# A change to a kernel

A Trainium2 kernel in raw Bass. Each change is traced through the code before it is run; then its result is given, and at the end why.

## The inputs

The reference program's inputs, by name, type and shape:

~~~text
L0_attn_x: float32 [4, 512, 128]
L0_attn_W_in: float32 [128, 512]
L0_attn_conv_w: float32 [256, 1, 4]
L0_attn_conv_b: float32 [256]
L0_attn_W_x: float32 [256, 40]
L0_attn_W_dt: float32 [8, 256]
L0_attn_b_dt: float32 [256]
L0_attn_A_log: float32 [256, 16]
L0_attn_D: float32 [256]
L0_attn_W_out: float32 [256, 128]
L0_ffn_gate_w: float32 [128, 32]
L0_ffn_gate_bias: float32 [32]
L0_ffn_shared_gate_w: float32 [128, 256]
L0_ffn_shared_down_w: float32 [128, 128]
L0_ffn_expert_gate_w: float32 [32, 128, 128]
L0_ffn_expert_down_w: float32 [32, 64, 128]
L1_attn_wq: float32 [128, 128]
L1_attn_wk: float32 [128, 128]
L1_attn_wv: float32 [128, 128]
L1_attn_wo: float32 [128, 128]
L1_attn_Aq: float32 [128, 8]
L1_attn_Bq: float32 [8, 128]
L1_attn_Av: float32 [128, 8]
L1_attn_Bv: float32 [8, 128]
L1_ffn_w_gate: int32 [384, 128]
L1_ffn_w_up: int32 [384, 128]
L1_ffn_w_down: int32 [128, 384]
~~~

## The kernel

This version passes the check below. Parts that the changes do not touch are left out, as marked.

~~~python
from contextlib import ExitStack
import numpy as np
import concourse.bass as bass
from concourse import mybir
F32 = mybir.dt.float32
BF16 = mybir.dt.bfloat16
I32 = mybir.dt.int32
U32 = mybir.dt.uint32
ALU = mybir.AluOpType
ACT = mybir.ActivationFunctionType
AX_X = mybir.AxisListType.X
P = 128
BATCH, SEQ = 4, 512
TILES = BATCH * SEQ // P
TPB = SEQ // P
HALVES = 2
STATES = 16
TAPS = 4
PAD = TAPS - 1
DT_RANK = 8
BC = 2 * STATES
PARTS = 3
EXPERTS, TOPK, EH = 32, 4, 64
PAIRS = EXPERTS // 2
SHARED = PAIRS
EPS = 1e-5
# ... lines 27 to 32 stand in the diff
HIDDEN, HID_CHUNKS = 384, 3
LORA_R, LORA_SCALE = 8, 32.0 / 8.0
QUANT = 1.0 / 127.0
N_STORES = 6
QUADS = 4
PERIODS = 16
W_SLOTS, REP_SLOTS = 4, 3
SCALE = float(DH) ** -0.5
def prepare(nc, D, T, ctx):
    sb = lambda n, s, d=F32: ctx.enter_context(nc.sbuf_tensor(n, s, d))
    sem = lambda n: ctx.enter_context(nc.semaphore(n))
    bank = ctx.enter_context(nc.psum_tensor("bank0", [P, 8, 512], F32))
    XI, RES, BCB, Z = 0, 2, 5, 6
    TURN, LOGITS = 4, 5
    logits = bank[:, LOGITS, :]
    COMB = 4
    stats = sb("stats", [P, TILES, 6])
    mean_var = sb("mean_var", [P, TILES, 2])
# ... lines 51 to 70 left out
    LOW = BC
# ... lines 72 to 78 left out
    early_du = sb("du", [P, BATCH - 1, HALVES, SEQ])
    early_delta = sb("delta", [P, BATCH - 1, HALVES, SEQ])
    delta = [early_delta[:, b] for b in range(BATCH - 1)] + [T["last_delta"][:]]
    du = [early_du[:, b] for b in range(BATCH - 1)] + [T["last_du"][:]]
    zpos = du
    xtm, xnP, A = T["xtm"], T["xnP"], T["A"]
    u, sres, low = T["u"], T["sres"], T["low"]
    x_in = [sem(f"x_in{g}") for g in range(BATCH)]
    ident_in, small_in, win_in, proj_in = sem("ident_in"), sem("small_in"), sem("win_in"), sem("proj_in")
    eps_set, pads_set, a_ready, a_neg, tap_ready = (sem(n) for n in ("eps_set", "pads_set", "a_ready", "a_neg", "tap_ready"))
# ... lines 89 to 92 left out
    xi_ready, res_ready, u_ready, sres_ready, low_kept, low_ready, z_ready = (sem(n) for n in (
        "xi_ready", "res_ready", "u_ready", "sres_ready", "low_kept", "low_ready", "z_ready"))
    conv_step, conv_ready, conv0_ready, u0_ready = (sem(n) for n in ("conv_step", "conv_ready", "conv0_ready",
                                                                     "u0_ready"))
    abs_done, expz_done, softlog_ready, zpos_done, delta_ready, skip_ready = (
        sem(n) for n in ("abs_done", "expz_done", "softlog_ready", "zpos_done", "delta_ready", "skip_ready"))
    du_ready = sem("du_ready")
    c_out, comb_out, delta_out, du_out = T["c_out"], T["comb_out"], T["delta_out"], T["du_out"]
# ... lines 101 to 105 left out
    n_small, n_proj = len(small), len(proj)
    block = ctx.enter_context(nc.Block())
    @block.sync
    def _(sp):
# ... lines 110 to 112 left out
        sp.dma_start(T["ident"][:], D["ident"]).then_inc(ident_in, 16)
        load_x(1)
        sp.dma_start(W_in[:], D["W_in"]).then_inc(win_in, 16)
        sp.dma_start(taps[:], D["taps"]).then_inc(win_in, 16)
        load_x(2)
        load_x(3)
        for dst, name in proj:
            sp.dma_start(dst, D[name]).then_inc(proj_in, 16)
        for dst, src in T["expert_loads"]:
            sp.dma_start(dst, src).then_inc(T["experts_in"], 16)
        def store_c(b):
            sp.wait_ge(low_kept, b + 1)
            sp.dma_start(T["c_dram"][b], low[STATES:BC, b, :]).then_inc(c_out[min(b, 1)], 16)
        def store_scan(b):
            sp.wait_ge(delta_ready, b + 1)
            sp.dma_start(T["delta_dram"][b].rearrange("k p t -> p k t"), delta[b]).then_inc(delta_out[b], 16)
            sp.wait_ge(du_ready, b + 1)
            sp.dma_start(T["du_dram"][b].rearrange("k p t -> p k t"), du[b]).then_inc(du_out[b], 16)
        for dst, src in T["w1_loads"]:
            sp.dma_start(dst, src).then_inc(T["w1_in"], 16)
        store_c(0)
        sp.wait_ge(c_out[0], 16)
# ... lines 135 to 156 stand in the diff
            sp.wait_ge(delta_out[b], 16)
            sp.wait_ge(du_out[b], 16)
    @block.gpsimd
    def _(pool):
        nc.gpsimd.memset(eps[:], EPS).then_inc(eps_set, 1)
        nc.gpsimd.memset(xnP[:, :, 0:PAD], 0.0).then_inc(pads_set, 1)
        for dst, name in small:
            pool.dma_start(dst[:], D[name]).then_inc(small_in, 16)
        pool.wait_ge(proj_in, 16 * n_proj)
        pool.wait_ge(ident_in, 16)
        for k in range(HALVES):
            nc.gpsimd.tensor_tensor(T["skip_diag"][:, k, :], T["ident"][:], skip[:, k:k + 1].to_broadcast([P, P]),
                                    ALU.mult).then_inc(skip_ready, 1)
        pool.wait_ge(skip_ready, HALVES)
    @block.scalar
    def _(act):
# ... lines 173 to 181 left out
        def gates(b):
            act.wait_ge(conv0_ready, b + 1)
            nc.scalar.activation(u[:, b, 0, :], bank[:, XI, :], ACT.Silu, bias=conv_b[:, 0:1]).then_inc(u0_ready, 1)
            act.wait_ge(res_ready, b + 1)
            nc.scalar.activation(sres[:, b], bank[:, RES:RES + 2, :], ACT.Silu).then_inc(sres_ready, 1)
            act.wait_ge(conv_ready, b + 1)
            nc.scalar.activation(u[:, b, 1, :], conv[:], ACT.Silu, bias=conv_b[:, 1:2]).then_inc(u_ready, 1)
        def low_rank(b):
            act.wait_ge(low_ready, b + 1)
            nc.scalar.copy(low[:, b, :], bank[0:LOW + DT_RANK, BCB, :]).then_inc(low_kept, 1)
        def absolute(b):
            act.wait_ge(z_ready, b + 1)
            for k in range(HALVES):
                ins = nc.scalar.activation(delta[b][:, k, :], bank[:, Z + k, :], ACT.Abs, bias=b_dt[:, k:k + 1])
            ins.then_inc(abs_done, 1)
        def exponential(b):
            act.wait_ge(abs_done, b + 1)
            nc.scalar.activation(delta[b], delta[b], ACT.Exp, scale=-1.0).then_inc(expz_done, 1)
        def logarithm(b):
            act.wait_ge(expz_done, b + 1)
            nc.scalar.activation(delta[b], delta[b], ACT.Ln, bias=1.0).then_inc(softlog_ready, 1)
# ... lines 203 to 210 left out
        act.wait_ge(proj_in, 16 * n_proj)
        gates(0)
        act.wait_ge(logits_ready, 1)
# ... lines 214 to 238 stand in the diff
        def statistics(b):
            dve.wait_ge(x_in[b], 16)
            for n in range(b * TPB, (b + 1) * TPB):
# ... lines 242 to 245 left out
        def normalise(b):
# ... lines 247 to 250 left out
            for n in range(b * TPB, (b + 1) * TPB):
                last = nc.vector.tensor_scalar(xn[:, n, :], xtm[:, n, :], mean_var[:, n, 0:1], rstd[:, n:n + 1],
                                               ALU.subtract, ALU.mult)
            last.then_inc(xn_ready, 1)
# ... lines 255 to 264 left out
        def convolve(b):
            dve.wait_ge(xi_ready, b + 1)
            if not isinstance(b, int) or b > 0:
                dve.wait_ge(u_ready, b)
            xi = bank[:, XI + 1, :]
            nc.vector.tensor_scalar(conv[:], xi, tap_columns[:, TAPS - 1:TAPS], None, ALU.mult).then_inc(conv_step, 1)
            for back in range(1, TAPS):
                dve.wait_ge(conv_step, b * (TAPS - 1) + back)
                tap = TAPS - 1 - back
                nc.vector.scalar_tensor_tensor(
                    out=conv[:, back:], in0=xi[:, 0:SEQ - back], scalar=tap_columns[:, tap:tap + 1],
                    in1=conv[:, back:], op0=ALU.mult, op1=ALU.add
                ).then_inc(conv_step if back < TAPS - 1 else conv_ready, 1)
        def positive(b):
            dve.wait_ge(abs_done, b + 1)
            for k in range(HALVES):
                ins = nc.vector.tensor_scalar(zpos[b][:, k, :], bank[:, Z + k, :], b_dt[:, k:k + 1], 0.0,
                                              ALU.add, ALU.max)
            ins.then_inc(zpos_done, 1)
        dve.wait_ge(proj_in, 16 * n_proj)
        convolve(0)
        dve.wait_ge(small_in, 16 * n_small)
        dve.wait_ge(scores_ready, 1)
        bias = gate_bias[:].unsqueeze(1).to_broadcast([P, TILES, EXPERTS])
        nc.vector.tensor_tensor(biased[:], scores[:], bias, ALU.add).then_inc(route, 1)
# ... lines 290 to 299 left out
        iota_b = iota[:].unsqueeze(1).to_broadcast([P, TILES, EXPERTS])
        step = 2
        for k in range(TOPK):
            chosen = top_f[:, :, k:k + 1].to_broadcast([P, TILES, EXPERTS])
# ... lines 304 to 306 left out
            if k > 0:
                nc.vector.tensor_tensor(hit[:, 0], hit[:, 0], hit[:, 1], ALU.add).then_inc(route, 1)
                step += 1
# ... lines 310 to 315 stand in the diff
        dve.wait_ge(route, step + 2)
        nc.vector.reciprocal(winv[:], wsum[:]).then_inc(route, 1)
        dve.wait_ge(route, step + 3)
        by_batch = lambda t: t.rearrange("p (b n) e -> p b n e", n=TPB)
# ... lines 320 to 343 stand in the diff
        def turn(b):
            pe.wait_ge(xn_ready, b + 1)
            for n in range(TPB):
                last = nc.tensor.transpose(bank[:, TURN + b, n * P:(n + 1) * P], xn[:, b * TPB + n, :], T["ident"][:])
            last.then_inc(turned, 1)
        def in_proj(b, first):
            if not first:
                pe.wait_ge(conv_ready, b)
            nc.tensor.matmul(bank[:, XI + 1, :], W_in[:, P:2 * P], xnP[:, b, PAD:], start=True, stop=True
# ... lines 353 to 355 left out
            for tap in range(TAPS):
                mm = nc.tensor.matmul(bank[:, XI, :], W_tap[:, tap, :], xnP[:, b, tap:tap + SEQ],
                                      start=(tap == 0), stop=(tap == TAPS - 1))
            mm.then_inc(conv0_ready, 1)
            if not first:
                pe.wait_ge(sres_ready, b)
            for k in range(HALVES):
                mm = nc.tensor.matmul(bank[:, RES + k, :], W_in[:, (2 + k) * P:(3 + k) * P], xnP[:, b, PAD:],
                                      start=True, stop=True)
            mm.then_inc(res_ready, 1)
        def b_and_c(b, first):
# ... lines 367 to 369 left out
            for k in range(HALVES):
                mm = nc.tensor.matmul(bank[0:LOW + DT_RANK, BCB, :], W_x[:, k, :], u[:, b, k, :],
                                      start=(k == 0), stop=(k == 1))
            mm.then_inc(low_ready, 1)
        def z(b):
# ... lines 375 to 377 left out
            for k in range(HALVES):
                mm = nc.tensor.matmul(bank[:, Z + k, :], W_dt[LOW:, k * P:(k + 1) * P], low[LOW:, b, :],
# ... lines 380 to 392 left out
        for n in range(TILES):
            cols = slice(PAD + (n % TPB) * P, PAD + (n % TPB + 1) * P)
            last = nc.tensor.matmul(logits[:, n * EXPERTS:(n + 1) * EXPERTS], xnP[:, n // TPB, cols], gate_w[:],
# ... lines 396 to 406 left out
        for n in range(TPB):
            last = nc.tensor.transpose(bank[:, COMB, n * P:(n + 1) * P], comb[:, n, :, :].rearrange("p b e -> p (b e)"), T["ident"][:])
        last.then_inc(comb_turned, 1)
# ... lines 410 to 412 left out
def load_c(sp, T, b, q):
    src = T["c_dram"][b, 4 * q:4 * q + 4, :].unsqueeze(0).to_broadcast([32, 4, SEQ])
    sp.dma_start(T["c_rep"][:, q, :], src).then_inc(T["c_in"][q], 16)
def load_weights(sp, T, n):
    e = n // PERIODS * EXPERTS + n % PERIODS * 2
    src = T["comb_dram"][e:e + 2, :].unsqueeze(0).to_broadcast([EH, 2, SEQ])
    sp.dma_start(T["w_rep"][:, n % W_SLOTS, :], src).then_inc(T["w_in"][n % W_SLOTS], 16)
def rep_of(n):
    return n // 8 * 2 + n % 2
def load_rows(sp, T, r, name):
    b, half, gp, slot = r // 4, r // 2 % 2, r % 2, r % REP_SLOTS
    for g in range(2):
        rows = T[name + "_dram"][b, half, 64 * gp + 32 * g:64 * gp + 32 * g + 32, :]
        sp.dma_start(T[name + "_rep"][:, slot, g, :], rows.unsqueeze(1).to_broadcast([32, 4, SEQ])
                     ).then_inc(T[name + "_in"][slot], 16)
def mix(nc, T, ctx):
    sb = lambda n, s, d=F32: ctx.enter_context(nc.sbuf_tensor(n, s, d))
    sem = lambda n: ctx.enter_context(nc.semaphore(n))
    bank = ctx.enter_context(nc.psum_tensor("bank1", [P, 8, 512], F32))
    DBU, SUM, B_BANK, V_BANK, O_BANK, G_BANK = 0, 2, 3, 4, 5, 6
    xnP, A, u, sres, low = T["xnP"], T["A"], T["u"], T["sres"], T["low"]
    delta_rep, du_rep, c_rep, w_rep = T["delta_rep"], T["du_rep"], T["c_rep"], T["w_rep"]
    N, M = PERIODS, PERIODS + 1
    NN, NX = BATCH * PERIODS, BATCH * HALVES
    A_SLOTS, C_SLOTS, G_SLOTS = 6, 4, 5
    dA = sb("dA", [P, A_SLOTS, 2, SEQ])
    h = sb("h", [P, 2, 2, SEQ])
    hC = sb("hC", [P, C_SLOTS, 2, SEQ])
# ... lines 441 to 444 left out
    B_ready, g_ready, v_ready, down_done, sums_done = (sem(n) for n in (
        "B_ready", "g_ready", "v_ready", "down_done", "sums_done"))
# ... lines 447 to 452 stand in the diff
    def last_period(r):
        return r // 2 * 8 + 6 + r % 2
    @block.sync
    def _(sp):
        def next_delta(r):
            if REP_SLOTS <= r < 4 * BATCH:
                sp.wait_ge(dA_ready, last_period(r - REP_SLOTS) + 1)
                load_rows(sp, T, r, "delta")
        def next_du(r):
            if REP_SLOTS <= r < 4 * BATCH:
                sp.wait_ge(dBu_done, last_period(r - REP_SLOTS) + 1)
# ... lines 464 to 466 left out
        for n in range(1, NN):
            if n == N:
                sp.wait_ge(T["delta_out"][BATCH - 1], 16)
                sp.wait_ge(T["du_out"][BATCH - 1], 16)
# ... lines 471 to 485 left out
    def _(pe):
# ... lines 487 to 512 left out
        def down(x):
# ... lines 514 to 516 left out
            if i < SHARED:
                pe.wait_ge(weighted_done, b * N + i + 1)
                src = weighted[:, i % 2, :]
            else:
                pe.wait_ge(hidden_done, x + 1)
                src = hidden_shared[:]
            w = T["down"][:, i, :] if i < SHARED else T["shared_down"][:]
            nc.tensor.matmul(bank[:, O_BANK, :], w, src, start=(i == 0), stop=(i == SHARED)).then_inc(down_done, 1)
        def sums(m):
            if m < 0:
                return
            x, q = m // QUADS, m % QUADS
            if q == 0:
                if x > 0:
# ... lines 531 to 537 stand in the diff
            mm.then_inc(sums_done, 1)
        spread_b(0)
# ... lines 540 to 543 left out
        for n in range(NN):
            b, i, x = n // N, n % N, unit(n)
            if n == NN - 1:
# ... lines 547 to 565 left out
                    down(x - 2)
            if n % 4 == 2:
# ... lines 568 to 577 stand in the diff
            if n >= NN:
                return
            r = rep_of(n)
            act.wait_ge(T["delta_in"][r % REP_SLOTS], 32 * (r // REP_SLOTS + 1))
            if n >= A_SLOTS:
                act.wait_ge(scan_done, n - A_SLOTS + 1)
            for g in range(2):
                scale = A[:, n // 8 % 2, n % 8 // 2, 2 * (n % 2) + g:2 * (n % 2) + g + 1]
                ins = nc.scalar.activation(dA[:, n % A_SLOTS, g, g:], delta_rep[:, r % REP_SLOTS, g, g:], ACT.Exp,
                                           scale=scale)
            ins.then_inc(dA_ready, 1)
        def silu(x):
# ... lines 590 to 594 left out
            nc.scalar.activation(silu_g[:, x % G_SLOTS, :], bank[:, G_BANK + x % 2, :], ACT.Silu).then_inc(silu_ready, 1)
        def keep_y(x):
            act.wait_ge(sums_done, QUADS * (x + 1))
            nc.scalar.copy(u[:, x // 2, x % 2, :], bank[:, SUM, :]).then_inc(y_kept, 1)
        def keep_out(b):
            act.wait_ge(down_done, M * (b + 1))
            nc.scalar.copy(xnP[:, b, PAD:], bank[:, O_BANK, :]).then_inc(out_kept, 1)
# ... lines 602 to 605 left out
        for n in range(NN):
# ... lines 607 to 620 left out
                    silu(x + 5)
            if n % 8 == 1 and n > 1:
# ... lines 623 to 629 stand in the diff
    def _(dve):
        def expert_hidden(x):
            b, i = x // M, x % M
            dve.wait_ge(v_ready, x + 1)
            dve.wait_ge(silu_ready, x + 1)
# ... lines 635 to 642 left out
            nc.vector.tensor_tensor(dst, silu_g[:, x % G_SLOTS, :], bank[:, V_BANK, :], ALU.mult).then_inc(hidden_done, 1)
# ... lines 644 to 646 left out
        for n in range(NN):
# ... lines 648 to 650 left out
            if n > 0:
                dve.wait_ge(scan_done, n)
            spread = bank[:, B_BANK, :].unsqueeze(1).to_broadcast([P, 2, SEQ])
            nc.vector.tensor_tensor(bank[:, DBU:DBU + 2, :], du_rep[:, r % REP_SLOTS], spread, ALU.mult
                                    ).then_inc(dBu_done, 1)
            if i == 0 and n > 0:
                expert_hidden(x - 1)
            if n == NN - 1:
                expert_hidden(x)
            dve.wait_ge(dBu_done, n + 1)
            dve.wait_ge(dA_ready, n + 1)
            if n >= 2:
                dve.wait_ge(hC_done, n - 1)
# ... lines 664 to 669 stand in the diff
            pool.wait_ge(y_kept, x + 1)
            y = u[:, x // 2, x % 2, :]
# ... lines 672 to 683 stand in the diff
                pool.wait_ge(down_done, unit(n - 2) + 1)
            nc.gpsimd.tensor_tensor(weighted[:, i % 2, :], hidden[:, i % 2, :], w_rep[:, n % W_SLOTS, :],
# ... lines 686 to 693 stand in the diff
        src = T[name][b].rearrange("h r c t -> h (r c) t")
        src = src[GH * g:GH * (g + 1)].rearrange("h r t -> r h t")
        sp.dma_start(rows[QK0:QK1, g, :, :], src).then_inc(T["stack_in"][g], 16)
def layer1(nc, D, T, out, ctx):
# ... lines 698 to 705 stand in the diff
    C, NX = HID_CHUNKS, BATCH * HID_CHUNKS
    NQ = TPB
    PCOLS = sum(SEQ - j * P for j in range(NQ))
    first = [sum(SEQ - i * P for i in range(j)) for j in range(NQ + 1)]
    G, NT = GROUPS, BATCH * GROUPS
    v_all = sb("v_all", [P, TILES, P])
    v_aug = sb("v_aug", [P, 2, TPB, GH, 32])
    q_rows, k_rows, q_free = T["q_rows"], T["k_rows"], T["q_free"]
    qk_parts = sb("qk_parts", [P, 2, 2, PARTS, SEQ], BF16)
    mixed = sb("mixed", [P, 2, SEQ])
    w_int = sb("w_int", [P, 3, HIDDEN], I32)
    w_ffn = sb("w_ffn", [P, 3, HIDDEN])
# ... lines 718 to 733 left out
    negmax = sb("negmax", [P, NQ, GH])
    negrest = sb("negrest", [P, NQ, GH])
    neg_parts = sb("neg_parts", [P, 2, NQ, PARTS, GH], BF16)
    neg_t = sb("neg_t", [PARTS * GH, 2, SEQ], BF16)
    probs = sb("probs", [P, 2, GH, PCOLS])
    avT = sb("avT", [P, SEQ])
    inv_sum = sb("inv_sum", [P, NQ, GH])
    att = sb("att", [P, NQ, P])
    attT = sb("attT", [P, SEQ])
    result = sb("result", [P, NQ, P])
# ... lines 744 to 751 stand in the diff
        "hg_ready", "hv_ready", "silu1_ready", "hid_done", "down_ready", "x2_done"))
    rot_ready, rope_done, v_ready, v_kept, turn_step = (sem(n) for n in (
        "rot_ready", "rope_done", "v1_ready", "v_kept", "turn_step"))
    parts_ready = [sem(f"parts_ready{k}") for k in range(2)]
    parts_out = [sem(f"parts_out{b}") for b in range(BATCH)]
    stack_in = T["stack_in"]
    m_in = [sem(f"m_in{k}") for k in range(2)]
    s1_ready, max_done, neg_step, neg_ready, m_turned, neg_t_ready = (sem(n) for n in (
        "s1_ready", "max_done", "neg_step", "neg_ready", "m_turned", "neg_t_ready"))
    v_set, s2a_ready, s2b_ready, p_a, p_b, av_done, avT_ready, av_turned, inv_done, att_done = (sem(n) for n in (
        "v_set", "s2a_ready", "s2b_ready", "p_a", "p_b", "av_done", "avT_ready", "av_turned", "inv_done", "att_done"))
    att_turned, attT_ready, o_ready, result_ready, result_out = (sem(n) for n in (
        "att_turned", "attT_ready", "o_ready", "result_ready", "result_out"))
    chunks = ([(0, (0, 1, 2, 3)), (1, (0, 1)), (1, (2, 3))] + [(i, (hl,)) for i in (2, 3) for hl in range(GH)])
    NCH = len(chunks)
    EARLY = 2 * NCH
    out_dram = out.rearrange("b (n p) c -> b p n c", p=P)
    block = ctx.enter_context(nc.Block())
    def s1_bank(n):
        return S1 + (n % 2 if n < EARLY else (n - EARLY) % S1_BANKS)
    def s1_before(n):
        for k in range(n - 1, -1, -1):
            if s1_bank(k) == s1_bank(n):
# ... lines 775 to 786 stand in the diff
    def _(sp):
        sp.dma_start(cos[:], D["cos"]).then_inc(table_in, 16)
        sp.dma_start(sin[:], D["sin"]).then_inc(table_in, 16)
        sp.dma_start(w_int[:], D["w_ffn"]).then_inc(wint_in, 16)
        sp.dma_start(w_o[:], D["wo"]).then_inc(wo_in, 16)
        def store_parts(b):
# ... lines 793 to 797 left out
            for c, part, n in ((0, 0, 3), (3, 1, 2), (5, 2, 1)):
                dst = T["k_stack"][b, :, :, c:c + n, :].rearrange("h r c t -> (h r) c t")
                src = qk_parts[:, b % 2, 1, part:part + 1, :].to_broadcast([P, n, SEQ])
                sp.dma_start(dst, src).then_inc(parts_out[b], 16)
        def place_max(t):
            sp.wait_ge(neg_t_ready, t + 1)
            for rows in (q_rows, q_free):
                sp.dma_start(rows[QK1:QK2, t % G, :, :], neg_t[:, t % 2, :]).then_inc(m_in[t % 2], 16)
        def store(b):
            sp.wait_ge(result_ready, b + 1)
# ... lines 808 to 815 stand in the diff
            load_stack(sp, T, t)
        store_parts(1)
# ... lines 818 to 820 left out
        for s in range(NT + 2):
            t = s + 3
            if G <= t < NT:
                if t % G == 0:
                    sp.wait_ge(parts_out[t // G], 16 * N_STORES)
                sp.wait_ge(s2b_ready, s * GH)
# ... lines 827 to 833 left out
    def _(pool):
# ... lines 835 to 839 left out
        def split(b, k):
            x, rest = rot_c[:, k, :], rot_s[:, k, :]
            hi, mid, low = (qk_parts[:, b % 2, k, m, :] for m in range(PARTS))
# ... lines 843 to 855 left out
        def split_max(t):
# ... lines 857 to 863 left out
            hi, mid, low = (neg_parts[:, t % 2, :, j, :] for j in range(PARTS))
# ... lines 865 to 891 left out
        pool.wait_ge(v_set, NT)
    @block.tensor
# ... lines 894 to 902 stand in the diff
                pe.wait_ge(x1_ready, b)
            for n in range(TPB):
                mm = nc.tensor.transpose(bank[:, MIXED, n * P:(n + 1) * P], mixed[:, b % 2, n * P:(n + 1) * P],
                                         ident[:])
            mm.then_inc(mixed_turned, 1)
        def turn_xn(b):
# ... lines 909 to 913 left out
            for n in range(TPB):
                mm = nc.tensor.transpose(bank[:, XN[b % 2], n * P:(n + 1) * P], u[:, b, 0, n * P:(n + 1) * P], ident[:])
            mm.then_inc(turned, 1)
        def rotated(b, k):
            if b >= BATCH:
                return
# ... lines 920 to 926 stand in the diff
                mm = nc.tensor.matmul(bank[:, ROT_BANK + j, :], w[:], xnT[:, b, :], start=True, stop=True)
            mm.then_inc(rot_ready, 1)
        def gate(x):
            if x >= NX:
# ... lines 931 to 935 left out
            else:
                pe.wait_ge(silu_ready, x)
            nc.tensor.matmul(bank[:, HG_BANK, :], w_ffn[:, 0, m * P:(m + 1) * P], xnT[:, b, :],
# ... lines 939 to 947 stand in the diff
        def value(b):
            if b == 0:
                pe.wait_ge(mixed_ready, BATCH)
            else:
                pe.wait_ge(x2_done, b)
            for n in range(TPB):
                mm = nc.tensor.matmul(bank[:, VAL_BANK, n * P:(n + 1) * P], xnT[:, b, n * P:(n + 1) * P], w_v[:],
                                      start=True, stop=True)
            mm.then_inc(v_ready, 1)
        def down(b):
            pe.wait_ge(hid_done, (b + 1) * C)
            pe.wait_ge(v_kept, b + 1)
            for n in range(TPB):
                for m in range(C):
                    mm = nc.tensor.matmul(bank[:, X_BANK, n * P:(n + 1) * P], hid[:, m, n * P:(n + 1) * P],
                                          w_ffn[:, 2, m * P:(m + 1) * P], start=(m == 0), stop=(m == C - 1))
            mm.then_inc(down_ready, 1)
        def max_chunk(t, n):
            if t >= NT:
                return
            if n == 0:
                pe.wait_ge(stack_in[t % G], 48 * (t // G + 1))
# ... lines 970 to 982 left out
            for s, hl in enumerate(heads):
                for rows, lo, hi in ((q_free, 0, i * P), (q_rows, i * P, width)):
                    if lo < hi:
                        mm = nc.tensor.matmul(dst[:, s * width + lo:s * width + hi],
# ... lines 987 to 989 left out
        def early(b, k):
            for n in early_chunks(b, k):
                max_chunk(n // NCH, n % NCH)
        def turn_max(t):
# ... lines 994 to 1002 left out
            if t > G and t % G == 2:
                pe.wait_ge(attT_ready, t // G)
            for i in range(NQ):
                src = neg_parts[:, t % 2, i].rearrange("p j h -> p (j h)")
                mm = nc.tensor.matmul(bank[0:PARTS * GH, M_BANK, i * P:(i + 1) * P], src, identb[:],
                                      start=True, stop=True)
            mm.then_inc(m_turned, 1)
        def scores(t, hl, half):
            if t >= NT:
                return
            h = t * GH + hl
            if hl == 0 and half == 0:
                pe.wait_ge(m_in[t % 2], 32 * (t // 2 + 1))
            if h > 0:
                pe.wait_ge((p_a, p_b)[half], h)
# ... lines 1018 to 1024 stand in the diff
                    if lo < hi:
                        mm = nc.tensor.matmul(bank[:, S2 + min(j, 2), at + lo - j * P:at + hi - j * P],
                                              k_rows[0:QK2, t % G, hl, j * P:(j + 1) * P],
                                              rows[0:QK2, t % G, hl, lo:hi], start=True, stop=True)
            mm.then_inc((s2a_ready, s2b_ready)[half], 1)
        def values(t, tiles):
            if not 0 <= t < NT:
                return
            if tiles[0] == 0:
                pe.wait_ge(v_set, t + 1)
# ... lines 1035 to 1041 stand in the diff
                    mm = nc.tensor.matmul(bank[32 * hl:32 * hl + 32, AV_BANK, j * P:SEQ], v_aug[:, t % 2, j, hl, :],
                                          probs[:, t % 2, hl, first[j]:first[j + 1]],
                                          start=(j == 0), stop=(j == NQ - 1))
            if tiles[-1] == NQ - 1:
                mm.then_inc(av_done, 1)
        def turn_values(t):
# ... lines 1048 to 1053 left out
            if t >= G and t % G == 0:
                pe.wait_ge(result_ready, t // G)
            for n in range(NQ):
                mm = nc.tensor.transpose(bank[:, T_BANK, n * P:(n + 1) * P], avT[:, n * P:(n + 1) * P], ident[:])
            mm.then_inc(av_turned, 1)
        def turn_att(b):
            pe.wait_ge(att_done, b * G + G)
            pe.wait_ge(neg_t_ready, min((b + 1) * G + 2, NT))
            for n in range(NQ):
                mm = nc.tensor.transpose(bank[:, M_BANK, n * P:(n + 1) * P], att[:, n, :], ident[:])
            mm.then_inc(att_turned, 1)
        def project(b):
            pe.wait_ge(attT_ready, b + 1)
            pe.wait_ge(neg_t_ready, min((b + 1) * G + 3, NT))
            for n in range(NQ):
                mm = nc.tensor.matmul(bank[:, T_BANK, n * P:(n + 1) * P], attT[:, n * P:(n + 1) * P], w_o[:],
                                      start=True, stop=True)
            mm.then_inc(o_ready, 1)
        pe.wait_ge(T["w1_in"], 16 * T["n_w1"])
        for k in range(2):
# ... lines 1074 to 1085 stand in the diff
        up(0)
        turn_xn(1)
        turn_mixed(2)
# ... lines 1089 to 1095 left out
        turn_mixed(3)
        down(0)
        gate(3)
        up(3)
        rotated(1, 0)
        value(1)
# ... lines 1102 to 1114 stand in the diff
            rotated(b, 0)
            up(C * b)
            early(b, 0)
            gate(C * b + 1)
            early(b, 1)
# ... lines 1120 to 1122 left out
            early(b, 2)
# ... lines 1124 to 1254 left out
            keep_values(s - 1)
            exps(s, 3, 0)
            exps(s, 3, 1)
# ... lines 1258 to 1267 stand in the diff
            xs = xtm[:, b * TPB:(b + 1) * TPB, :]
            nc.vector.tensor_tensor(xs, xs, bank[:, MIXED, :].rearrange("p (n c) -> p n c", c=P),
                                    ALU.add).then_inc(x1_ready, 1)
            dve.wait_ge(x1_ready, b + 1)
# ... lines 1272 to 1286 left out
        def lora_weights():
            dve.wait_ge(lora_ready, 1)
            for w, k in ((w_q, 0), (w_v, 1)):
                nc.vector.scalar_tensor_tensor(out=w[:], in0=bank[:, LORA, k * P:(k + 1) * P], scalar=LORA_SCALE,
                                               in1=w[:], op0=ALU.mult, op1=ALU.add).then_inc(w_ready, 1)
            dve.wait_ge(w_ready, 2)
            for w, ws in ((w_q, w_qs), (w_k, w_ks)):
                nc.vector.tensor_copy(ws[:, 0::2], w[:, 1::2]).then_inc(w_ready, 1)
                nc.vector.tensor_copy(ws[:, 1::2], w[:, 0::2]).then_inc(w_ready, 1)
# ... lines 1296 to 1318 left out
        def reduce_chunk(t, n):
# ... lines 1320 to 1325 left out
            src = bank[:, s1_bank(done), 0:len(heads) * width].rearrange("p (h k) -> p h k", k=width)
            if n == 0 and t >= 2:
                dve.wait_ge(neg_step, 4 * (t - 2) + 1)
            nc.vector.reduce_max(rowmax[:, t % 2, i, heads[0]:heads[-1] + 1], src, AX_X).then_inc(max_done, 1)
        def early(b, k):
            for n in early_chunks(b, k):
                reduce_chunk(n // NCH, n % NCH)
        def normalise(t):
# ... lines 1334 to 1337 left out
            src = bank[:, T_BANK, :].rearrange("p (n h d) -> p n h d", n=NQ, h=GH)
            nc.vector.reciprocal(inv_sum[:], src[:, :, :, DH]).then_inc(inv_done, 1)
            dve.wait_ge(inv_done, t + 1)
            if g == 0 and t > 0:
                dve.wait_ge(att_turned, t // G)
            dst = att[:, :, g * GH * DH:(g + 1) * GH * DH].rearrange("p n (h d) -> p n h d", h=GH)
            nc.vector.tensor_tensor(dst, src[:, :, :, 0:DH], inv_sum[:].unsqueeze(3).to_broadcast([P, NQ, GH, DH]),
                                    ALU.mult).then_inc(att_done, 1)
        def finish(b):
            dve.wait_ge(o_ready, b + 1)
            if b > 0:
                dve.wait_ge(result_out, 16 * b)
# ... lines 1350 to 1358 stand in the diff
        statistics(1)
        mix_outputs(3)
# ... lines 1361 to 1369 left out
        add_ffn(0)
        normalise_input(3)
# ... lines 1372 to 1383 stand in the diff
            hidden(C * b)
            early(b, 0)
            early(b, 1)
            early(b, 2)
            rope(b, 1)
            hidden(C * b + 1)
            early(b, 3)
            early(b, 4)
            hidden(C * b + 2)
            early(b, 5)
# ... lines 1394 to 1396 left out
        for s in range(NT + 2):
# ... lines 1398 to 1403 left out
            if done is not None:
                finish(done)
            for n in range(8, NCH):
                reduce_chunk(s + 2, n)
        dve.wait_ge(result_ready, BATCH)
def program(nc, D, out):
    with ExitStack() as ctx:
        T = {}
        def tensors(stack, table):
            for name, (shape, dt) in table.items():
                T[name] = stack.enter_context(nc.sbuf_tensor(name, shape, dt))
        tensors(ctx, {
            "xtm": ([P, TILES, P], F32), "ident": ([P, P], F32), "identb": ([P, P], BF16),
            "u": ([P, BATCH, HALVES, SEQ], F32), "xnP": ([P, BATCH, PAD + SEQ], F32),
            "w_out": ([P, HALVES, P], F32), "w_q": ([P, P], F32), "w_k": ([P, P], F32), "w_v": ([P, P], F32),
            "lora_a": ([LORA_R, 2, P], F32), "lora_b": ([LORA_R, 2, P], F32)})
        T["w1_loads"] = [(T["lora_a"][:, 0, :], D["Aq_t"]), (T["lora_a"][:, 1, :], D["Av_t"]),
                         (T["lora_b"][:, 0, :], D["Bq"]), (T["lora_b"][:, 1, :], D["Bv"]),
                         (T["w_q"][:], D["wq"]), (T["w_k"][:], D["wk"]), (T["w_v"][:], D["wv"])]
        T["n_w1"] = len(T["w1_loads"])
        T["w1_in"] = ctx.enter_context(nc.semaphore("w1_in"))
        T["experts_in"] = ctx.enter_context(nc.semaphore("experts_in"))
        with ExitStack() as layer0:
# ... lines 1427 to 1443 left out
            T["comb_out"] = layer0.enter_context(nc.semaphore("comb_out"))
# ... lines 1445 to 1456 left out
def kernel(**inputs):
# ... lines 1458 to 1462 left out
    I = {k: np.asarray(v) for k, v in inputs.items()}
# ... lines 1464 to 1475 left out
    theta = (np.arange(SEQ, dtype=np.float32)[:, None]
             / np.float32(10000.0) ** (np.arange(0, DH, 2, dtype=np.float32) / DH)[None, :])
    spread = lambda t: np.tile(np.repeat(t.T, 2, axis=0), (HEADS, 1))
    sign = np.tile(np.array([-1, 1], np.float32), P // 2)[:, None]
    row, at = np.arange(QK0)[:, None], (np.arange(SEQ) % P)[None, :]
    k_mask = np.where(at == 2 * row, 2.0 ** -48, np.where(at == 2 * row + 1, 2.0 ** 48, 0.0))
    q_mask = np.where(at < 2 * row, -2.0 ** 78, np.where(at == 2 * row, -2.0 ** -18, 0.0))
    ffn = np.stack([I["L1_ffn_w_gate"].T, I["L1_ffn_w_up"].T,
# ... lines 1484 to 1491 stand in the diff
        "taps": np.broadcast_to(I["L0_attn_conv_w"][0:P, 0, :].T[None], (P, TAPS, P)),
        "conv_b": halves(I["L0_attn_conv_b"]), "tap_columns": I["L0_attn_conv_w"][P:, 0, :],
        "W_x": np.concatenate([w_x[:, :, DT_RANK:], w_x[:, :, 0:DT_RANK]], axis=2), "W_dt": I["L0_attn_W_dt"],
        "b_dt": halves(I["L0_attn_b_dt"]), "a_log": packed(I["L0_attn_A_log"]), "D": halves(I["L0_attn_D"]),
        "W_out": halves(I["L0_attn_W_out"]), "gate_w": I["L0_ffn_gate_w"],
        "gate_bias": np.broadcast_to(I["L0_ffn_gate_bias"][None, :], (P, EXPERTS)),
# ... lines 1498 to 1500 left out
        "ident": ident, "identb": ident.astype(bf16), "sel_b": sel_b.reshape(STATES, QUADS, P), "sel_sum": sel_sum,
# ... lines 1502 to 1504 left out
    feed, D = {}, {}
    for name, a in arrays.items():
        a = np.ascontiguousarray(a)
        feed["in_" + name] = a
        D[name] = nc.dram_tensor("in_" + name, a.shape, mb.dt.from_np(a.dtype), kind="ExternalInput").ap()
# ... lines 1510 to 1513 left out
~~~

## The check

Each version is built for the chip and then run in the instruction-level simulator with its race detector on. The run must end, and the outputs must be finite and agree with the reference within bounds. A version can fail by a data race, a semaphore race, a deadlock, NaN or inf, wrong values, a read of memory that it has not written, or a refusal by the build. The simulator fills memory that was never written with NaN and refuses most reads of bytes that still belong to an earlier tile. The race detector takes semaphore waits and drains, with what follows from them, as order. Queue order serves between TensorE's matmuls and transposes, except in the row-tile case below; on another engine it does not order a compute instruction's write after an earlier compute instruction's read, whatever the distance. It also counts as data races, when nothing orders them, two engines on one PSUM bank and 32-partition quadrant, reads included; two matmuls from different row tiles of one tiling mode into one bank and quadrant; and two Pool instructions in which different Q7 cores both read or both write the same 16 partitions, the cores being counted from each operand's start partition. A wait on an engine's compute instruction covers its earlier compute instructions. Most reads of SBUF or PSUM bytes last written under another tensor's name are refused, padding included.

## Change 1, to the kernel above

~~~diff
--- before.py
+++ after.py
@@ -27,6 +27,7 @@
 HEADS, DH = 16, 8
 GROUPS, GH = 4, 4
 COMBOS = 6
+MAMBA = (3, 6, 4, 5)
 QK0 = 64
 QK1 = QK0 + COMBOS * DH
 QK2 = QK1 + PARTS
@@ -135,22 +136,21 @@
         for q in range(QUADS):
             load_c(sp, T, 0, q)
         store_c(1)
+        store_scan(0)
+        sp.wait_ge(delta_out[0], 16)
+        sp.wait_ge(du_out[0], 16)
+        for r in range(2):
+            load_rows(sp, T, r, "delta")
+            load_rows(sp, T, r, "du")
         store_c(2)
         sp.wait_ge(comb_ready, 1)
         sp.dma_start(T["comb_dram"], combT[:]).then_inc(comb_out, 16)
         sp.wait_ge(comb_out, 16)
         for n in range(W_SLOTS):
             load_weights(sp, T, n)
-        store_scan(0)
-        sp.wait_ge(delta_out[0], 16)
-        sp.wait_ge(du_out[0], 16)
-        for r in range(2):
-            load_rows(sp, T, r, "delta")
-            load_rows(sp, T, r, "du")
-        for b in range(1, BATCH - 1):
+        store_c(BATCH - 1)
+        for b in range(1, BATCH):
             store_scan(b)
-        store_c(BATCH - 1)
-        store_scan(BATCH - 1)
         sp.wait_ge(T["experts_in"], 16 * len(T["expert_loads"]))
         sp.wait_ge(c_out[1], 16 * (BATCH - 1))
         for b in range(1, BATCH - 1):
@@ -214,25 +214,27 @@
         nc.scalar.activation(scores[:].rearrange("p a b -> p (a b)"), logits, ACT.Sigmoid).then_inc(scores_ready, 1)
         gates(1)
         low_rank(0)
-        for b in range(2, BATCH):
-            gates(b)
-            absolute(b - 2)
-            low_rank(b - 1)
-        L = BATCH - 1
+        gates(2)
+        absolute(0)
+        low_rank(1)
+        exponential(0)
+        act.wait_ge(small_in, 16 * n_small)
+        nc.scalar.activation(A[:], A[:], ACT.Exp).then_inc(a_ready, 1)
+        logarithm(0)
+        gates(3)
+        absolute(1)
+        low_rank(2)
         act.wait_ge(comb_turned, 1)
         nc.scalar.copy(combT[:], bank[:, COMB, :]).then_inc(comb_ready, 1)
-        for b in range(L - 1):
-            exponential(b)
-        absolute(L - 1)
-        exponential(L - 1)
-        low_rank(L)
-        act.wait_ge(small_in, 16 * n_small)
-        nc.scalar.activation(A[:], A[:], ACT.Exp).then_inc(a_ready, 1)
-        for b in range(L):
-            logarithm(b)
-        absolute(L)
-        exponential(L)
-        logarithm(L)
+        exponential(1)
+        absolute(2)
+        low_rank(3)
+        exponential(2)
+        logarithm(1)
+        logarithm(2)
+        absolute(3)
+        exponential(3)
+        logarithm(3)
         act.wait_ge(comb_ready, 1)
     @block.vector
     def _(dve):
@@ -310,6 +312,13 @@
                 dve.wait_ge(route, step)
         convolve(2)
         positive(0)
+        def finish(b):
+            dve.wait_ge(zpos_done, b + 1)
+            dve.wait_ge(softlog_ready, b + 1)
+            nc.vector.tensor_tensor(delta[b], zpos[b], delta[b], ALU.add).then_inc(delta_ready, 1)
+            dve.wait_ge(delta_ready, b + 1)
+            dve.wait_ge(u_ready, b + 1)
+            nc.vector.tensor_tensor(du[b], delta[b], u[:, b], ALU.mult).then_inc(du_ready, 1)
         nc.vector.tensor_tensor(scores[:], scores[:], hit[:, 0], ALU.mult).then_inc(route, 1)
         dve.wait_ge(route, step + 1)
         nc.vector.reduce_sum(wsum[:], scores[:], AX_X).then_inc(route, 1)
@@ -320,24 +329,16 @@
         nc.vector.tensor_tensor(comb[:].rearrange("p n b e -> p b n e"), by_batch(scores[:]),
                                 by_batch(winv[:].unsqueeze(2).to_broadcast([P, TILES, EXPERTS])),
                                 ALU.mult).then_inc(comb_done, 1)
-        for b in range(3, BATCH):
-            convolve(b)
-        def finish(b):
-            dve.wait_ge(softlog_ready, b + 1)
-            nc.vector.tensor_tensor(delta[b], zpos[b], delta[b], ALU.add).then_inc(delta_ready, 1)
-            dve.wait_ge(delta_ready, b + 1)
-            dve.wait_ge(u_ready, b + 1)
-            nc.vector.tensor_tensor(du[b], delta[b], u[:, b], ALU.mult).then_inc(du_ready, 1)
-        for b in range(1, BATCH - 1):
-            positive(b)
-        dve.wait_ge(zpos_done, BATCH - 1)
-        for b in range(BATCH - 1):
-            finish(b)
+        convolve(3)
+        finish(0)
+        positive(1)
         dve.wait_ge(a_ready, 1)
         nc.vector.tensor_scalar(A[:], A[:], -1.0, None, ALU.mult).then_inc(a_neg, 1)
-        positive(BATCH - 1)
-        dve.wait_ge(zpos_done, BATCH)
-        finish(BATCH - 1)
+        positive(2)
+        finish(1)
+        positive(3)
+        finish(2)
+        finish(3)
         dve.wait_ge(a_neg, 1)
     @block.tensor
     def _(pe):
@@ -447,6 +448,7 @@
     dA_ready, silu_ready, out_kept, y_kept = (sem(n) for n in ("dA_ready", "silu_ready", "out_kept", "y_kept"))
     zero_set, dBu_done, scan_done, hidden_done = (sem(n) for n in ("zero_set", "dBu_done", "scan_done", "hidden_done"))
     hC_done, weighted_done, y_done = (sem(n) for n in ("hC_done", "weighted_done", "y_done"))
+    hC_last, y_last, mamba_done = (sem(n) for n in ("hC_last", "y_last", "mamba_done"))
     block = ctx.enter_context(nc.Block())
     def unit(n):
         return n // N * M + n % N
@@ -531,7 +533,7 @@
                     pe.wait_ge(y_kept, x)
                 nc.tensor.matmul(bank[:, SUM, :], T["skip_diag"][:, x % 2, :], u[:, x // 2, x % 2, :], start=True,
                                  stop=False)
-            pe.wait_ge(hC_done, 2 * m + 2)
+            pe.wait_ge(hC_done, min(2 * m + 2, NN - 1))
             for g in range(4):
                 mm = nc.tensor.matmul(bank[32 * g:32 * g + 32, SUM, :], T["sel_sum"][:],
                                       hC[:, (2 * m + g // 2) % C_SLOTS, g % 2, :], start=False, stop=(q == QUADS - 1))
@@ -568,10 +570,21 @@
                 gate(x + 4)
             if n < NN - 1:
                 value(x + 1)
+        def mamba(b):
+            pe.wait_ge(y_done, HALVES * (b + 1))
+            for k in range(HALVES):
+                nc.tensor.matmul(bank[:, MAMBA[b], :], T["w_out"][:, k, :], u[:, b, k, :], start=(k == 0), stop=(k == 1)
+                                 ).then_inc(mamba_done, 1)
         last = BATCH * M - 1
+        pe.wait_ge(dBu_done, NN)
+        mamba(0)
+        pe.wait_ge(hC_last, 1)
         sums(NN // 2 - 1)
         for x in range(last - 2, last + 1):
             down(x)
+        pe.wait_ge(silu_ready, last)
+        mamba(1)
+        pe.wait_ge(mamba_done, 2 * HALVES)
     @block.scalar
     def _(act):
         def decay(n):
@@ -623,7 +636,6 @@
                 keep_y(n // 8 - 1)
             if i == 1 and n > 1:
                 keep_out(n // N - 1)
-        keep_y(NX - 1)
         keep_out(BATCH - 1)
         act.wait_ge(out_kept, BATCH)
     @block.vector
@@ -664,6 +676,16 @@
             nc.vector.tensor_tensor_scan(row(h[:, n % 2]), row(dA[:, n % A_SLOTS]), row(bank[:, DBU:DBU + 2, :]), 0.0,
                                          ALU.mult, ALU.add).then_inc(scan_done, 1)
             expert_hidden(x + 1 if n == NN - 1 else x)
+        last = NN - 1
+        dve.wait_ge(scan_done, NN)
+        dve.wait_ge(T["c_in"][QUADS - 1], 16 * BATCH)
+        dve.wait_ge(sums_done, (last - C_SLOTS) // 2 + 1)
+        nc.vector.tensor_tensor(hC[:, last % C_SLOTS], h[:, last % 2],
+                                c_rep[:, QUADS - 1, :].unsqueeze(1).to_broadcast([P, 2, SEQ]), ALU.mult).then_inc(hC_last, 1)
+        dve.wait_ge(sums_done, QUADS * NX)
+        nc.vector.tensor_tensor(u[:, BATCH - 1, 1, :], bank[:, SUM, :], sres[:, BATCH - 1, 1, :], ALU.mult
+                                ).then_inc(y_last, 1)
+        dve.wait_ge(y_last, 1)
     @block.gpsimd
     def _(pool):
         def gated(x):
@@ -672,12 +694,13 @@
             nc.gpsimd.tensor_tensor(y, y, sres[:, x // 2, x % 2, :], ALU.mult).then_inc(y_done, 1)
         for n in range(NN):
             b, i, q, x = n // N, n % N, n % 8 // 2, unit(n)
-            pool.wait_ge(scan_done, n + 1)
-            pool.wait_ge(T["c_in"][q], 16 * (b + 1))
-            if n >= C_SLOTS:
-                pool.wait_ge(sums_done, (n - C_SLOTS) // 2 + 1)
-            nc.gpsimd.tensor_tensor(hC[:, n % C_SLOTS], h[:, n % 2],
-                                    c_rep[:, q, :].unsqueeze(1).to_broadcast([P, 2, SEQ]), ALU.mult).then_inc(hC_done, 1)
+            if n < NN - 1:
+                pool.wait_ge(scan_done, n + 1)
+                pool.wait_ge(T["c_in"][q], 16 * (b + 1))
+                if n >= C_SLOTS:
+                    pool.wait_ge(sums_done, (n - C_SLOTS) // 2 + 1)
+                nc.gpsimd.tensor_tensor(hC[:, n % C_SLOTS], h[:, n % 2],
+                                        c_rep[:, q, :].unsqueeze(1).to_broadcast([P, 2, SEQ]), ALU.mult).then_inc(hC_done, 1)
             pool.wait_ge(hidden_done, x + 1)
             pool.wait_ge(T["w_in"][n % W_SLOTS], 16 * (n // W_SLOTS + 1))
             if n >= 2:
@@ -686,8 +709,7 @@
                                     ALU.mult).then_inc(weighted_done, 1)
             if n % 8 == 2 and n > 2:
                 gated(n // 8 - 1)
-        gated(NX - 1)
-        pool.wait_ge(y_done, NX)
+        pool.wait_ge(y_done, NX - 1)
 def load_stack(sp, T, t):
     b, g = t // GROUPS, t % GROUPS
     for rows, name in ((T["q_rows"], "q_stack"), (T["k_rows"], "k_stack"), (T["q_free"], "q_stack")):
@@ -698,8 +720,8 @@
     sb = lambda n, s, d=F32: ctx.enter_context(nc.sbuf_tensor(n, s, d))
     sem = lambda n: ctx.enter_context(nc.semaphore(n))
     bank = ctx.enter_context(nc.psum_tensor("bank2", [P, 8, 512], F32))
-    MAMBA, MIXED, XN, LORA = 3, 0, (1, 7), 7
-    HG_BANK, ROT_BANK, HV_BANK, X_BANK, VAL_BANK = 2, 3, 5, 6, 6
+    MIXED, XN, LORA = 0, (1, 7), 7
+    HG_BANK, ROT_BANK, HV_BANK, X_BANK, VAL_BANK = 2, 3, 6, 5, 5
     S1, S1_BANKS, S2, AV_BANK, M_BANK, T_BANK = 0, 3, 3, 6, 7, 7
     xtm, ident, identb, xnP, u = T["xtm"], T["ident"], T["identb"], T["xnP"], T["u"]
     w_q, w_k, w_v, lora_a, lora_b = T["w_q"], T["w_k"], T["w_v"], T["lora_a"], T["lora_b"]
@@ -744,8 +766,8 @@
     table_in, wint_in, rows_in, wo_in, eps_set, ones_set = (sem(n) for n in (
         "table_in", "wint_in", "rows_in", "wo_in", "eps1_set", "ones_set"))
     lora_ready, w_ready, w_cast = (sem(n) for n in ("lora_ready", "w_ready", "w_cast"))
-    mamba_ready, mixed_ready, mixed_turned, x1_ready = (sem(n) for n in (
-        "mamba_ready", "mixed_ready", "mixed_turned", "x1_ready"))
+    mamba_later, mixed_ready, mixed_turned, x1_ready = (sem(n) for n in (
+        "mamba_later", "mixed_ready", "mixed_turned", "x1_ready"))
     stat_done, aggr_done, std_done, rstd_done, xn_ready, turned, xnT_ready = (sem(n) for n in (
         "stat1_done", "aggr1_done", "std1_done", "rstd1_done", "xn1_ready", "turned1", "xnT1_ready"))
     hg_ready, hv_ready, silu_ready, hid_done, down_ready, x2_done = (sem(n) for n in (
@@ -775,12 +797,8 @@
                 return k
         return None
     def early_chunks(b, k):
-        if b == 1:
-            return [k - 4] if k >= 4 else []
-        if b == 0:
-            return []
-        n = 4 + 9 * (b - 2) + k
-        return [n] if k < 7 else [n, n + 1]
+        n = NCH * (b - 2) + (0, 2, 3, 4, 6, 7, 8, 9)[k]
+        return range(n, n + (2, 1, 1, 2, 1, 1, 1, 2)[k])
     def batch_of(t):
         return t // G if 0 <= t < NT and t % G == G - 1 else None
     @block.sync
@@ -808,8 +826,7 @@
             sp.dma_start(out_dram[b], result[:]).then_inc(result_out, 16)
         for rows, name, lo, hi in ((q_rows, "q_mask", 0, QK0), (k_rows, "k_mask", 0, QK0), (q_free, "no_mask", 0, QK0),
                                    (k_rows, "ones", QK1, QK2)):
-            src = D[name].unsqueeze(1).to_broadcast([hi - lo, G * GH, SEQ])
-            sp.dma_start(rows[lo:hi].rearrange("p g h t -> p (g h) t"), src).then_inc(rows_in, 16)
+            sp.dma_start(rows[lo:hi].rearrange("p g h t -> p (g h t)"), D[name]).then_inc(rows_in, 16)
         store_parts(0)
         sp.wait_ge(parts_out[0], 16 * N_STORES)
         for t in range(G):
@@ -894,9 +911,9 @@
     def _(pe):
         def mamba(b):
             for k in range(HALVES):
-                mm = nc.tensor.matmul(bank[:, MAMBA + b, :], T["w_out"][:, k, :], u[:, b, k, :],
+                mm = nc.tensor.matmul(bank[:, MAMBA[b], :], T["w_out"][:, k, :], u[:, b, k, :],
                                       start=(k == 0), stop=(k == 1))
-            mm.then_inc(mamba_ready, 1)
+            mm.then_inc(mamba_later, 1)
         def turn_mixed(b):
             pe.wait_ge(mixed_ready, b + 1)
             if b >= 1:
@@ -920,7 +937,7 @@
             pe.wait_ge(xnT_ready, b + 1)
             if b + k == 0:
                 pe.wait_ge(w_ready, 6)
-                pe.wait_ge(mixed_ready, 2)
+                pe.wait_ge(mixed_ready, 3)
             else:
                 pe.wait_ge(rope_done, 2 * (2 * b + k))
             for j, w in enumerate(((w_q, w_qs), (w_k, w_ks))[k]):
@@ -939,9 +956,7 @@
                              start=True, stop=True).then_inc(hg_ready, 1)
         def up(x):
             b, m = x // C, x % C
-            if x == 0:
-                pe.wait_ge(mixed_ready, 3)
-            else:
+            if x > 0:
                 pe.wait_ge(hid_done, x)
             nc.tensor.matmul(bank[:, HV_BANK, :], w_ffn[:, 1, m * P:(m + 1) * P], xnT[:, b, :],
                              start=True, stop=True).then_inc(hv_ready, 1)
@@ -1018,7 +1033,7 @@
             elif half == 0:
                 pe.wait_ge(rope_done, 4 * BATCH)
             else:
-                pe.wait_ge(hid_done, NX)
+                pe.wait_ge(x2_done, BATCH)
             for j in (2 * half, 2 * half + 1):
                 at = 2 * P if j == 3 else 0
                 for rows, lo, hi in ((q_rows, j * P, (j + 1) * P), (q_free, (j + 1) * P, SEQ)):
@@ -1035,7 +1050,7 @@
                 if t > 0:
                     pe.wait_ge(avT_ready, t)
                 else:
-                    pe.wait_ge(x2_done, BATCH)
+                    pe.wait_ge(hid_done, NX)
                 pe.wait_ge(p_b, (t + 1) * GH)
             for j in tiles:
                 for hl in range(GH):
@@ -1074,12 +1089,10 @@
             mm = nc.tensor.matmul(bank[:, LORA, k * P:(k + 1) * P], lora_a[:, k, :], lora_b[:, k, :],
                                   start=True, stop=True)
         mm.then_inc(lora_ready, 1)
-        mamba(0)
-        mamba(1)
         turn_mixed(0)
         mamba(2)
+        turn_mixed(1)
         mamba(3)
-        turn_mixed(1)
         turn_xn(0)
         rotated(0, 0)
         gate(0)
@@ -1102,13 +1115,9 @@
         gate(4)
         turn_xn(3)
         up(4)
-        early(1, 4)
         rotated(1, 1)
-        early(1, 5)
         gate(5)
-        early(1, 6)
         up(5)
-        early(1, 7)
         down(1)
         gate(6)
         for b in range(2, BATCH):
@@ -1258,10 +1267,10 @@
     @block.vector
     def _(dve):
         def mix_outputs(b):
-            dve.wait_ge(mamba_ready, b + 1)
             if b >= 2:
+                dve.wait_ge(mamba_later, b - 1)
                 dve.wait_ge(mixed_turned, b - 1)
-            nc.vector.tensor_tensor(mixed[:, b % 2, :], xnP[:, b, PAD:], bank[:, MAMBA + b, :],
+            nc.vector.tensor_tensor(mixed[:, b % 2, :], xnP[:, b, PAD:], bank[:, MAMBA[b], :],
                                     ALU.add).then_inc(mixed_ready, 1)
         def statistics(b):
             dve.wait_ge(mixed_turned, b + 1)
@@ -1350,9 +1359,9 @@
             nc.vector.tensor_tensor(result[:], xtm[:, b * TPB:(b + 1) * TPB, :],
                                     bank[:, T_BANK, :].rearrange("p (n c) -> p n c", c=P),
                                     ALU.add).then_inc(result_ready, 1)
-        lora_weights()
         mix_outputs(0)
         mix_outputs(1)
+        lora_weights()
         statistics(0)
         mix_outputs(2)
         normalise_input(0)
@@ -1372,12 +1381,8 @@
         hidden(3)
         rope(1, 0)
         hidden(4)
-        early(1, 4)
         rope(1, 1)
-        early(1, 5)
-        early(1, 6)
         hidden(5)
-        early(1, 7)
         add_ffn(1)
         for b in range(2, BATCH):
             rope(b, 0)
@@ -1484,8 +1489,8 @@
                     I["L1_ffn_w_down"].T.reshape(HID_CHUNKS, P, P).swapaxes(0, 1).reshape(P, HIDDEN)], axis=1)
     arrays = {
         "cos": spread(np.cos(theta)), "sin": spread(np.sin(theta)) * sign,
-        "q_mask": q_mask.astype(bf16), "k_mask": k_mask.astype(bf16), "no_mask": np.zeros((QK0, SEQ), bf16),
-        "ones": np.ones((PARTS, SEQ), bf16), "w_ffn": ffn,
+        "q_mask": np.tile(q_mask, (1, HEADS)).astype(bf16), "k_mask": np.tile(k_mask, (1, HEADS)).astype(bf16),
+        "no_mask": np.zeros((QK0, HEADS * SEQ), bf16), "ones": np.ones((PARTS, HEADS * SEQ), bf16), "w_ffn": ffn,
         "Aq_t": I["L1_attn_Aq"].T, "Av_t": I["L1_attn_Av"].T, "Bq": I["L1_attn_Bq"], "Bv": I["L1_attn_Bv"],
         "wq": I["L1_attn_wq"], "wk": I["L1_attn_wk"], "wv": I["L1_attn_wv"], "wo": I["L1_attn_wo"],
         "x": I["L0_attn_x"], "W_in": I["L0_attn_W_in"],
~~~

### Trace

1. The hunks, in order.
 - `MAMBA = (3, 6, 4, 5)` becomes global.
 - `prepare` SP: `store_scan(0)` and the row loads move ahead of `store_c(2)`.
 - `prepare` ACT: gates, exponential and logarithm are interleaved, and A's Exp moves earlier.
 - `prepare` DVE: `finish` moves up and gains a `zpos_done` wait.
 - `mix` gets semaphores `hC_last`, `y_last`, `mamba_done`. `sums` waits on `min(2 * m + 2, NN - 1)`. PE gains `mamba(0)` and `mamba(1)` into banks 3 and 6 of `bank1`.
 - `keep_y(NX - 1)` and `gated(NX - 1)` go. DVE takes the last hC product and the last gated y.
 - `layer1`: HV moves to bank 6, X and VAL to bank 5. Early chunks are only for b of 2 and 3. The masks are loaded flat. `mamba(0)` and `mamba(1)` go, and `mix_outputs` precedes `lora_weights`.

2. `prepare`, ACT and DVE: can they block each other? `gates(2)` needs `conv_ready` 3, from `convolve(2)`. `absolute(0)` releases `positive(0)`. `logarithm(0)` stands before `gates(3)` and needs only `expz_done` 1. `convolve(3)` stands before `finish(0)`, so `gates(3)` gets `conv_ready` 4. `positive(1)` waits for `abs_done` 2, which follows `gates(3)`. `positive(2)` precedes `finish(1)`, and `positive(3)` needs `abs_done` 4, after `logarithm(2)`, which needs no DVE finish. The printed chain has no cycle. PE lines 367 to 369, 375 to 377 and 380 to 392 are left out; they decide only the PE side.

3. `finish(b)` reads `zpos[b]` and `delta[b]`: `zpos_done` b+1 and `softlog_ready` b+1 cover both. Exponentials run 0,1,2,3 and logarithms 0,1,2,3, so each counter value means the same batch as before. `a_ready` is 1 before the negation.

4. `prepare` SP: `store_scan(0)` needs `delta_ready` 1 and `du_ready` 1, which need softlog 0, zpos 0 and `u_ready` 1. None depends on the later comb or c stores. The row loads wait for `delta_out[0]` and `du_out[0]` at 16, so the DRAM read follows the landed write. Each store keeps its own wait. The order holds.

5. Last period in `mix`: NN = 64. Pool skips n = 63, so `hC_done` ends at 63. `sums(31)` waits for min(64, 63) = 63 and, just ahead of it, `hC_last` 1; m = 30 still waits for 62. DVE's product waits for `scan_done` 64, `c_in[3]` 64 and `sums_done` (63-4)//2+1 = 30. Slot 63 % 4 = 3 was read by `sums(29)`, which 30 covers. No circular wait, since `sums(31)` and what PE issues behind it come after the product, and none of the product's waits needs them.

6. Last y: `keep_y` runs at n = 9..57 for x = 0..6, and `gated` at n = 10..58 for 0..6, so `y_done` reaches 7 = NX-1. DVE waits for `sums_done` 32 and then reads bank 2 (SUM). PE's later matmuls write banks 5 and 6, so no bank conflict. The earlier PE read of `u[:, 3, 1, :]` by the skip matmul is covered by the same wait. The block's end orders layer 1's reads.

7. `mamba(0)` in `mix`: `y_done` 2 covers u batch 0. Bank 3 is B_BANK, read by the dBu products; `dBu_done` 64 covers the last. `mamba(1)`: `y_done` 4, bank 6 = G_BANK + 0, read by `silu` of even x. `last` is 67, and `silu_ready` 67 covers x = 66, the last even one. Silu of 67 uses bank 7. `w_out` is not in `w1_loads`; its load is in left-out lines, and `experts_in` is drained in `prepare`. Writes inside `mix` are safe.

8. Who writes the banks that `mix_outputs(0)` reads? In `mix`, `bank = ctx.enter_context(nc.psum_tensor("bank1", [P, 8, 512], F32))`, and its `mamba` writes `bank[:, MAMBA[b], :]` for b = 0, 1: banks 3 and 6 under the name `bank1`. In `layer1`, `bank` is `nc.psum_tensor("bank2", [P, 8, 512], F32)`. Each of the two takes 8 banks of 2 KiB, 16 KiB per partition, and the Trainium skill's page "PSUM — Partial Sum Buffer" gives exactly 16 KiB per partition, so `bank2` must occupy the bytes of `bank1` after it is released.

9. Does anything rewrite banks 3 and 6 under `bank2` first? DVE's first lines in `layer1` are `mix_outputs(0)` and `mix_outputs(1)`, with no PSUM wait at b < 2. PE begins with the LORA matmuls (bank 7), `turn_mixed(0)` (bank 0), `mamba(2)` (bank 4) and later `mamba(3)` (bank 5). The first PE write to bank 3 is `rotated(0, 0)`, after `mixed_ready` 3, and to bank 6 is `up(0)`, later still. So `nc.vector.tensor_tensor(mixed[:, b % 2, :], xnP[:, b, PAD:], bank[:, MAMBA[b], :], ALU.add)` at b = 0 reads bytes last written as `bank1`. The check refuses most reads of bytes last written under another tensor's name. The silicon would hold the right values, as nothing clears the data, but the check tests ownership. This happens on every schedule.

10. Remaining `layer1` places. `mix_outputs(2)` waits for `mamba_later` 1 and `mixed_turned` 1, and `mamba(2)` comes after `turn_mixed(0)`; `turn_mixed(1)` needs `x1_ready` 1 from `statistics(0)`, which precedes `mix_outputs(2)`. `rotated(0, 0)` writes banks 3 and 4 after `mixed_ready` 3; `up(0)` in bank 6 follows it. `value(0)` in bank 5 waits for `mixed_ready` 4, past the bank 5 read. Second-half scores in bank 5 wait for `x2_done` 4; AV in bank 6 waits for `hid_done` NX. All consistent.

11. Early chunks: NCH = 3 + 8 = 11. Counts 2,1,1,2,1,1,1,2 sum to 11, starts 0,2,3,4,6,7,8,9 are contiguous, and b = 2, 3 cover 0..21 = EARLY. PE and DVE share the function. The masks are tiled to 16 x 512 = 8192 columns, matching `p (g h t)`.

12. Forecast: no race or cycle appears in the printed lines, and the one certain fault is the first DVE read in `layer1`, of bank 3 under `bank2` while the last writer is `bank1`. That is a refused read of another tensor's bytes.

Verdict before the run: it reads memory that it has not written, or goes out of bounds (chance of passing: 6 in 100).

### Result

The version read memory that it had not written, or went out of bounds.

~~~text
RuntimeError: Attempt to read data for psum tensor bank2 (id: 3) accessed memory that's potentially conflicting with
  - bank1 (line 432, 
~~~

## Trying a fix

Step 9 found this fault, with step 8's ownership: the refused tensor `bank2` is `layer1`'s; `bank1`, line 432, is `mix`'s, and the message is cut after that. One PSUM tensor must own all three stages: each fills all eight banks, so `program` allocates it before `prepare`.

~~~diff
--- before.py
+++ after.py
@@ -43,5 +43,5 @@
     sb = lambda n, s, d=F32: ctx.enter_context(nc.sbuf_tensor(n, s, d))
     sem = lambda n: ctx.enter_context(nc.semaphore(n))
-    bank = ctx.enter_context(nc.psum_tensor("bank0", [P, 8, 512], F32))
+    bank = T["bank"]
     XI, RES, BCB, Z = 0, 2, 5, 6
     TURN, LOGITS = 4, 5
@@ -430,5 +430,5 @@
     sb = lambda n, s, d=F32: ctx.enter_context(nc.sbuf_tensor(n, s, d))
     sem = lambda n: ctx.enter_context(nc.semaphore(n))
-    bank = ctx.enter_context(nc.psum_tensor("bank1", [P, 8, 512], F32))
+    bank = T["bank"]
     DBU, SUM, B_BANK, V_BANK, O_BANK, G_BANK = 0, 2, 3, 4, 5, 6
     xnP, A, u, sres, low = T["xnP"], T["A"], T["u"], T["sres"], T["low"]
@@ -720,5 +720,5 @@
     sb = lambda n, s, d=F32: ctx.enter_context(nc.sbuf_tensor(n, s, d))
     sem = lambda n: ctx.enter_context(nc.semaphore(n))
-    bank = ctx.enter_context(nc.psum_tensor("bank2", [P, 8, 512], F32))
+    bank = T["bank"]
     MIXED, XN, LORA = 0, (1, 7), 7
     HG_BANK, ROT_BANK, HV_BANK, X_BANK, VAL_BANK = 2, 3, 6, 5, 5
@@ -1414,5 +1414,5 @@
 def program(nc, D, out):
     with ExitStack() as ctx:
-        T = {}
+        T = {"bank": ctx.enter_context(nc.psum_tensor("bank", [P, 8, 512], F32))}
         def tensors(stack, table):
             for name, (shape, dt) in table.items():
~~~

`mix` writes banks 3 and 6 and `layer1` reads them under the same name, so the read is no longer refused; the bank numbers and waits stay. PSUM use stays at eight banks, now held throughout, which fails only if left-out lines allocate PSUM elsewhere. The ordinary risk is a second fault hidden behind this early stop, such as a wait in left-out lines that no longer fits the moved HV, X and VAL banks. Chance of passing: 83 in 100.

The patched version passed the check.

The patched version passed, so one owner for the bytes ends the refusal; it was not run on a chip. Addresses, waits and schedule are unchanged, so the patch only quiets the check. "One PSUM tensor must own all three stages" is too strong: only `mix` and `layer1` hand banks over, and `prepare` joins because the shared tensor, allocated before it, fills PSUM. Given up is the refusal of stale reads across stages. The call order in `program` stands in left-out lines.

## Why change 1 failed

The deciding rule is the check's, which goes by the owner of bytes and not by their address: most reads of bytes last written under another tensor's name are refused, as this one was. Before the change all four projections were written and read inside `layer1`, under one name. By the code a chip would likely read the right values, since no printed instruction overwrites the banks in between; not run. Only the checker objects.

The trace in hindsight. The forecast was right, and steps 8 and 9 decided it. Step 6 holds on "PE's later matmuls write banks 5 and 6, so no bank conflict": after `sums(31)`, PE runs `down(65)`, `down(66)`, `down(67)` into bank 5 and `mamba(1)` into bank 6, and bank 2 is untouched. Recounted: the `sums_done` threshold 30, `hC_done` 63, `last` 67, 11 chunks and 8192 mask columns hold. Steps 2 and 7 rested partly on left-out lines, the PE side of `prepare` and the load of `w_out`. The patched version keeps the same schedule and passed, which supports the other conclusions on races and cycles.

To carry over. When a change puts a producer and its reader into different functions, compare the tensor name each uses for the bytes, since this check refuses most reads of bytes last written under another name, even where address and data are the same.
